# Forward pass of eight attention, expert, gated and fast-weight layers

A Trainium2 kernel in raw Bass, and a series of changes to it. Each change is traced through the code, then its result is given.

The kernel runs the layers listed in `RUN` on a resident activation `x`, with one hand-written instruction stream per engine and explicit semaphores between them. An attention layer handles eight groups of four heads; each group has twelve steps, four for query half `qh` 0 and eight for `qh` 1. Per step PE writes scores to banks 0 to 3, the scalar engine exponentiates them into `pbuf`, Pool masks the diagonal blocks, and PE accumulates the values product in bank 4. `out_copy` moves bank 4 to `oraw(qh)`, and the sync queue stores numerators to `num_d` and denominators to `den_d`, which are loaded again after the last group. `s.av_mm`, `s.o_sb`, `s.o_st0` and `s.o_st1` order the accumulation, the copy and the stores; `s.o_sb` starts at 1 and `s.o_st1` at 128.

## The inputs

The reference program's inputs, by name, type and shape:

~~~text
L0_attn_a_x: float32 [2, 1024, 128]
L0_attn_a_cpe1_w: float32 [128, 1, 3]
L0_attn_a_cpe1_b: float32 [128]
L0_attn_a_norm1_g: float32 [128]
L0_attn_a_norm1_b: float32 [128]
L0_attn_a_in_w: float32 [128, 128]
L0_attn_a_in_b: float32 [128]
L0_attn_a_actp_w: float32 [128, 128]
L0_attn_a_actp_b: float32 [128]
L0_attn_a_dwc_w: float32 [128, 1, 3]
L0_attn_a_dwc_b: float32 [128]
L0_attn_a_qk_w: float32 [128, 256]
L0_attn_a_qk_b: float32 [256]
L0_attn_a_lepe_w: float32 [128, 1, 3]
L0_attn_a_lepe_b: float32 [128]
L0_attn_a_out_w: float32 [128, 128]
L0_attn_a_out_b: float32 [128]
L0_attn_a_cpe2_w: float32 [128, 1, 3]
L0_attn_a_cpe2_b: float32 [128]
L0_attn_a_norm2_g: float32 [128]
L0_attn_a_norm2_b: float32 [128]
L0_attn_a_fc1_w: float32 [128, 512]
L0_attn_a_fc1_b: float32 [512]
L0_attn_a_fc2_w: float32 [512, 128]
L0_attn_a_fc2_b: float32 [128]
L0_attn_b_spectral_basis: float32 [2, 512, 32]
L0_attn_b_W_qkv: float32 [384, 128]
L0_attn_b_W_out: float32 [128, 128]
L0_attn_b_a: float32 []
L0_attn_b_b: float32 []
L0_attn_b_dt: float32 []
L0_ffn_w_switch: float32 [128, 8]
L0_ffn_b_switch: float32 [8]
L0_ffn_w1: float32 [8, 128, 512]
L0_ffn_b1: float32 [8, 512]
L0_ffn_w2: float32 [8, 512, 128]
L0_ffn_b2: float32 [8, 128]
L1_attn_a_wq: float32 [128, 128]
L1_attn_a_wk: float32 [128, 128]
L1_attn_a_wv: float32 [128, 128]
L1_attn_a_in_proj_w: float32 [384, 128]
L1_attn_a_in_proj_b: float32 [384]
L1_attn_a_out_w: float32 [128, 128]
L1_attn_a_out_b: float32 [128]
L1_attn_b_W0: float32 [128, 128]
L1_attn_b_A_init: float32 [128, 8]
L1_attn_b_B_init: float32 [8, 128]
L1_attn_b_log_lr: float32 [128]
L1_attn_b_Wq: float32 [128, 128]
L1_attn_b_Wk: float32 [128, 128]
L1_attn_b_Wv: float32 [128, 128]
L1_attn_b_Wo: float32 [128, 128]
L1_attn_b_Wg: float32 [128, 128]
L1_attn_b_ln_g: float32 [128]
L1_attn_b_ln_b: float32 [128]
L1_attn_b_ls_g: float32 [128]
L1_ffn_enc_W: float32 [128, 256]
L1_ffn_enc_b: float32 [256]
L1_ffn_s2c_W: float32 [256, 64]
L1_ffn_s2c_b: float32 [64]
L1_ffn_rW1: float32 [64, 64]
L1_ffn_rb1: float32 [64]
L1_ffn_rW2: float32 [64, 8]
L1_ffn_rb2: float32 [8]
L1_ffn_We1: float32 [8, 64, 128]
L1_ffn_be1: float32 [8, 128]
L1_ffn_We2: float32 [8, 128, 64]
L1_ffn_be2: float32 [8, 64]
L1_ffn_c2s_W: float32 [64, 256]
L1_ffn_c2s_b: float32 [256]
L1_ffn_dec_W: float32 [256, 128]
L1_ffn_dec_b: float32 [128]
L1_ffn_ln_g: float32 [128]
L1_ffn_ln_b: float32 [128]
~~~

## The kernel

This version passes the check below. Parts that the changes do not touch are left out, as marked.

~~~python
from contextlib import ExitStack
import concourse.bass as bass
from concourse import mybir
F32 = mybir.dt.float32
BF16 = mybir.dt.bfloat16
F16 = mybir.dt.float16
I32 = mybir.dt.int32
ALU = mybir.AluOpType
ACT = mybir.ActivationFunctionType
AX = mybir.AxisListType.X
RUN = ["mlla", "moe", "fhn", "moe", "causal", "gated", "fastw", "gated"]
P = 128
B, N, C = 2, 1024, 128
T = B * N
NT = T // P
CW = 512
NC = T // CW
TC = CW // P
H, D = 16, 8
NG = 4
GROUPS = B * NG
KT = N // P
E, CAP, HID = 8, 128, 512
SLOTS = E * CAP
M = 64
NEG = -1.0e30
UNITS = 12
MAXU = 48
RSQRT_SEED = 1597463007.0
COLS = [
    [("ident", 128), ("rot", 128), ("rotT", 128), ("blockm", 128), ("headm", 16),
     ("cpe1", 4), ("g1", 1), ("bn1", 1), ("inb", 1), ("actb", 1), ("dwc", 4), ("qb", 1), ("kb", 1), ("lepe", 4),
     ("outb", 1), ("cpe2", 4), ("g2", 1), ("bn2", 1), ("fc1b", 4), ("fc2b", 1),
     ("in", 128), ("actp", 128), ("qw", 128), ("kw", 128), ("ow", 128), ("fc1", 512), ("fc2", 512)],
# ... lines 35 to 44 left out
ROWS = [("bsw", 8), ("rev", 8), ("base", 8), ("b2", E * 128), ("rb2", 8), ("fing", 128), ("finb", 128), ("pos", N),
        ("vb", 128), ("one", 1)]
def places(cols, start=0):
    at = {}
    for name, width in cols:
        at[name] = (start, width)
        start += width
    return at, start
W_AT, W_END = {}, [0]
for _part in COLS:
    _a, _e = places(_part, W_END[-1])
    W_AT.update(_a)
    W_END.append(_e)
R_AT, R_WIDTH = places(ROWS)
K_AT, K_WIDTH = places([("cmask", P), ("fmask", P), ("tri", P), ("ones", P), ("iota", SLOTS), ("esel", E * P)])
TAB_AT, TAB_WIDTH = places([("cosT", N), ("sinT", N)])
SEMS = """k_in tab_in x_in w_in row_in dve_chain out_done
ln_tn uT u tokT tok y resT res
c1 lin silu xi xc v kq_relu kq_min kq_exp qk rden_den rden_ev kmean vtokT vtok gacc gev z_st z_ld z_rc z_fs z_fl
mnum att olin x2 x3 fc1 hid fc2
lg oh cum slot parts slotT slotrow slot_st slot_ld onehot disp xg h_mm h_act y_mm yparts st_oh comb
qkv_mm q_sb k_sb vt_mm v_sb v_st0 v_st1 hi mid lo qs_st rope_mm rope
pm_ld0 pm_ld1 pe_ld0 pe_ld1 rows_ld0 rows_ld1 mx_mm mx_red mx_fin mT m_sp st_mm pexp pmask av_mm o_sb o_st0 o_st1
fd_ld f_sig f_pre f_out f_st fb_ld oT ofin
w0x w0 lwk lks lerr lgrad lq lv lo1 lgm lwo
qk_mm ktokT ktok hi2 rs2 mid2 rs rope_t v_one mx_cmb m_pt x_dn ly0 lgs llr prep
e_mm e_sp s_mm cont r_mm th l_mm d12 sg gates gT gTs x_mm x_rl g_mm x_h a_mm a_sb c_mm c_sb dd_mm dd_sb""".split()
class Sems:
    pass
def build(nc, x_d, w_d, r_d, k_d, tab_d, out_d):
    with ExitStack() as ctx:
        def sb(name, shape, dt):
            return ctx.enter_context(nc.sbuf_tensor(name, shape, dt))
        s = Sems()
        s.__dict__.update({name: ctx.enter_context(nc.semaphore(name)) for name in SEMS})
        wt = sb("weights", [P, W_END[-1]], F32)
        rows = sb("rows", [P, R_WIDTH], F32)
        x = sb("x", [P, NT, C], F32)
        tn = sb("tn", [P, 2, NT, C], F32)
        u = sb("u", [P, T], F32)
        heap = sb("heap", [P, 10, T], F32)
        ps = ctx.enter_context(nc.psum_tensor("ps", [P, 8, CW], F32))
        st6 = sb("st6", [P, NT, 6], F32)
        sm = sb("sm", [P, 8, NT], F32)
        identb = sb("identb", [P, P], BF16)
        maskb = sb("maskb", [P, 2, P], BF16)
        mx = sb("mx", [P, 2, 2, 2, KT], F32)
        mneg = sb("mneg", [P, 32], F32)
        msp = sb("msp", [32, 2, 3, P], BF16)
        mrs = sb("mrs", [32, 2, P], F32)
        small = sb("small", [P, 64], F32)
        qs_d = nc.dram_tensor("qs", (GROUPS, 4, 48, N), BF16, kind="Internal").ap()
        ks_d = nc.dram_tensor("ks", (GROUPS, 4, 51, N), BF16, kind="Internal").ap()
        vs_d = nc.dram_tensor("vs", (GROUPS, P, KT * 128), F32, kind="Internal").ap()
        num_d = nc.dram_tensor("num", (GROUPS, 4, D, N), F32, kind="Internal").ap()
        den_d = nc.dram_tensor("den", (GROUPS, 4, N), F32, kind="Internal").ap()
        fac_d = nc.dram_tensor("fac", (GROUPS, 4, N), F32, kind="Internal").ap()
        trib = sb("trib", [P, P], BF16)
# ... lines 103 to 110 left out
        slot_d = nc.dram_tensor("slotrow", (NT, P), F16, kind="Internal").ap()
        def w(name, rows_=P):
            a, n = W_AT[name]
            return wt[0:rows_, a:a + n]
        def wc(name, j, n=P, rows_=P):
            a, _ = W_AT[name]
            return wt[0:rows_, a + j * n:a + j * n + n]
        def kw(name):
            a, n = K_AT[name]
            return heap[:, 0:2, :].rearrange("p a b -> p (a b)")[:, a:a + n]
        def row(name):
            a, n = R_AT[name]
            return rows[:, a:a + n]
        def A(k, a=0, b=T):
            return heap[:, k, a:b]
        def ch(c):
            return c * CW, (c + 1) * CW
        def halves(k):
            v = heap[:, k, :].bitcast(BF16)
            return v[:, 0:T], v[:, T:2 * T]
        def bank(b, a=0, e=CW):
            return ps[:, b, a:e]
        ident = w("ident")
        plan, ln, tr, tk, yy = [], 0, 0, 0, 0
        seen = {}
        for kind in RUN:
            plan.append((kind, seen.get(kind, 0), ln, tr, tk, yy))
            seen[kind] = seen.get(kind, 0) + 1
            ln += {"mlla": 3, "gated": 2, "fastw": 2}.get(kind, 1)
            tr += {"mlla": 3, "fastw": 2}.get(kind, 1)
            tk += {"mlla": 2, "gated": 1}.get(kind, 0)
            yy += 0 if kind == "gated" else 1
        attn_of = {}
        for kind in RUN:
            if kind in ("fhn", "causal"):
                attn_of[kind] = len(attn_of)
        block = ctx.enter_context(nc.Block())
        def pbuf(k):
            return heap[:, k, :].rearrange("p (j q) -> p j q", j=4)
        def qe(par):
            return halves(2 + par)[0].rearrange("p (j t) -> p j t", j=2)
        def ke(par):
            return halves(2 + par)[1].rearrange("p (j t) -> p j t", j=2)
        def qm(par):
            return halves(5 + par)[0].rearrange("p (j t) -> p j t", j=2)
        def km(par):
            return halves(5 + par)[1].rearrange("p (j t) -> p j t", j=2)
        def vst(par):
            return heap[:, 4, par * 1024:(par + 1) * 1024].rearrange("p (k j r) -> p k j r", k=KT, j=4)
        def oraw(h):
            return heap[:, 7, h * CW:(h + 1) * CW]
        QH, QMI = halves(2)
        QL, KH = halves(3)
        KMI, KL = halves(4)
        SPLITQ = [QH, QH, QMI, QMI, QH, QL]
        SPLITK = [KH, KMI, KH, KMI, KL, KH]
        def onehot(t):
            return heap[:, 3, :].bitcast(BF16).rearrange("p (k s) -> p k s", k=4)[:, t % 4, :]
        def back(e):
            return halves(7 + 2 * (e % 4 // 2))[e % 2]
        def hbuf(e):
            return heap[:, 6, 1024 + (e % 2) * CW:1024 + (e % 2) * CW + CW].rearrange("p (j q) -> p j q", j=4)
        def vp(k):
            return heap[:, 7 + k, :].rearrange("p (t h r) -> p t h r", t=TC, h=H)
        pm_ld, pe_ld, rows_ld = (s.pm_ld0, s.pm_ld1), (s.pe_ld0, s.pe_ld1), (s.rows_ld0, s.rows_ld1)
        v_st, o_st = (s.v_st0, s.v_st1), (s.o_st0, s.o_st1)
        def strips():
            k = 0
            for j2 in range(2):
                for qt in range(KT):
                    for kc in range(1 + qt // 4):
                        width = min(CW, (qt + 1) * P - kc * CW)
                        for jp in range(2):
                            yield k, jp, j2, qt, kc, width
                            k += 1
        STRIPS = list(strips())
        STEPS = [(qh, kt, max(0, kt - 4 * qh) * P) for qh in range(2) for kt in range(4 * qh + 4)]
        @block.sync
        def _(sp):
            sp.dma_start(x[:, :, :], x_d.rearrange("(t p) c -> p t c", p=P)).then_inc(s.x_in, 16)
            sp.dma_start(heap[:, 0:2, :].rearrange("p a b -> p (a b)")[:, 0:K_WIDTH], k_d).then_inc(s.k_in, 16)
            for k in range(3):
                sp.dma_start(wt[:, W_END[k]:W_END[k + 1]], w_d[:, W_END[k]:W_END[k + 1]]).then_inc(s.w_in, 16)
                if k == 0:
                    sp.dma_start(rows[:, :], r_d.partition_broadcast(P)).then_inc(s.row_in, 16)
            def mlla():
                sp.wait_ge(s.rden_ev, 4)
                for b in range(B):
# ... lines 199 to 208 left out
            def broadcast_fac(slot, done):
                for b in range(B):
                    heads = fac_d[b * NG:(b + 1) * NG].rearrange("g j t -> (g j) t").unsqueeze(1)
                    sp.dma_start(heap[:, slot, b * N:(b + 1) * N], heads.broadcast_to((H, D, N))).then_inc(done, 16)
            def moe(n):
                sp.wait_ge(s.slotrow, n + 1)
                sp.dma_start(slot_d, halves(8)[1].bitcast(F16)[0:NT, 0:P]).then_inc(s.slot_st, 16)
                sp.wait_ge(s.slot_st, 16 * (n + 1))
                sp.dma_start(halves(8)[0].bitcast(F16), slot_d.rearrange("t p -> (t p)").partition_broadcast(P)
                             ).then_inc(s.slot_ld, 16)
            def stage_exp(a, i, par):
                for jp in range(2):
                    r0 = 64 * jp
                    sp.dma_start(qe(par)[r0:r0 + 48], qs_d[i].rearrange("(j e) r t -> e r j t", e=2)[jp]
                                 ).then_inc(pe_ld[par], 16)
                    sp.dma_start(ke(par)[r0:r0 + 51], ks_d[i].rearrange("(j e) r t -> e r j t", e=2)[jp]
                                 ).then_inc(pe_ld[par], 16)
                sp.dma_start(heap[:, 4, par * 1024:(par + 1) * 1024], vs_d[i]).then_inc(pe_ld[par], 16)
                sp.wait_ge(s.m_sp, GROUPS * a + i + 1)
                for jp in range(2):
                    for k in range(3):
                        sp.dma_start(qe(par)[64 * jp + 48 + k:64 * jp + 49 + k],
                                     msp[16 * jp:16 * jp + 16, par, k, :]).then_inc(rows_ld[par], 16)
            def store_out(a, i):
                for qh in range(2):
                    sp.wait_ge(s.o_sb, 2 * (GROUPS * a + i) + (qh + 2))
                    for j in range(4):
                        sp.dma_start(num_d[i, j, :, qh * CW:(qh + 1) * CW], oraw(qh)[32 * j:32 * j + D]
                                     ).then_inc(o_st[qh], 16)
                        sp.dma_start(den_d[i, j:j + 1, qh * CW:(qh + 1) * CW], oraw(qh)[32 * j + D:32 * j + D + 1]
                                     ).then_inc(o_st[qh], 16)
            def attention(a):
                for c in range(NC):
                    b, k0 = c // 2, (c % 2) * TC
                    sp.wait_ge(s.v_sb, NC * a + c + 1)
                    for t in range(TC):
                        sp.dma_start(vs_d[b * NG:(b + 1) * NG, :, (k0 + t) * 128:(k0 + t + 1) * 128]
                                     .rearrange("g p r -> p g r"),
                                     heap[:, 7 + c % 2, t * 512:(t + 1) * 512].rearrange("p (g r) -> p g r", g=NG)
                                     ).then_inc(v_st[c % 2], 16)
                if a == 0:
                    sp.wait_ge(s.prep, 1)
                    for k in range(3):
                        sp.dma_start(ks_d[:, :, 48 + k, :].rearrange("i j t -> (i j) t"), orow[:, :]
                                     ).then_inc(s.qs_st, 16)
                sp.wait_ge(s.lo, 2 * (a + 1))
                for k in range(6):
                    for src, dst in ((SPLITQ[k], qs_d), (SPLITK[k], ks_d)):
                        for b in range(B):
                            sp.dma_start(dst[b * NG:(b + 1) * NG, :, 8 * k:8 * k + 8, :]
                                         .rearrange("g j d t -> (g j) d t"),
                                         src[:, b * N:(b + 1) * N]).then_inc(s.qs_st, 16)
                sp.wait_ge(s.qs_st, 16 * (3 + 24 * (a + 1)))
                for k in range(2):
                    sp.wait_ge(v_st[k], 16 * TC * 2 * (a + 1))
                stage_exp(a, 0, 0)
                stage_exp(a, 1, 1)
                with sp.Fori(0, GROUPS // 2 - 1) as it:
                    for par in range(2):
                        i = 2 * it + par
                        store_out(a, i)
                        sp.wait_ge(s.av_mm, UNITS * GROUPS * a + UNITS * (i + 1))
                        stage_exp(a, i + 2, par)
                for i in (GROUPS - 2, GROUPS - 1):
                    store_out(a, i)
                for k in range(2):
                    sp.wait_ge(o_st[k], 128 * (GROUPS * (a + 1) + k))
                sp.wait_ge(s.pm_ld0, 64 * 5 * (a + 1))
                sp.wait_ge(s.pm_ld1, 64 * 4 * (a + 1))
                sp.dma_start(A(5, 0, 256), den_d.rearrange("i j t -> (i j t)").rearrange("(p f) -> p f", p=P)
                             ).then_inc(s.fd_ld, 16)
                for b in range(B):
                    sp.dma_start(A(2, b * N, (b + 1) * N),
                                 num_d[b * NG:(b + 1) * NG].rearrange("g j d t -> (g j d) t")).then_inc(s.fd_ld, 16)
                sp.wait_ge(s.f_out, a + 1)
                sp.dma_start(fac_d.rearrange("i j t -> (i j t)").rearrange("(p f) -> p f", p=P),
                             A(5, 256, 512)).then_inc(s.f_st, 16)
                sp.wait_ge(s.f_st, 16 * (a + 1))
                broadcast_fac(3, s.fb_ld)
            for bi, (kind, n, ln0, tr0, tk0, y0) in enumerate(plan):
                if kind == "causal":
                    sp.wait_ge(s.res, NC * bi)
                    sp.dma_start(A(2), tab_d).then_inc(s.tab_in, 16)
                if kind == "mlla":
                    mlla()
                elif kind == "moe":
                    moe(n)
                elif kind in attn_of:
                    attention(attn_of[kind])
            nout = len(RUN)
            sp.wait_ge(s.res, NC * nout)
            sp.dma_start(out_d.rearrange("(t p) c -> p t c", p=P), x[:, :, :]).then_inc(s.out_done, 16)
            sp.wait_ge(s.out_done, 16)
        def chain(eng, sem):
            count = [0]
            def link(ins):
                count[0] += 1
                ins.then_inc(sem, 1)
                eng.wait_ge(sem, count[0])
            return link
        def bc(ap, shape):
            return ap.broadcast_to(shape)
        @block.tensor
        def _(pe):
            def ln_T(n, k):
                pe.wait_ge(s.u, NC * k)
                for c in range(NC):
                    pe.wait_ge(s.ln_tn, NC * n + c + 1)
                    for t in range(TC):
                        m = pe.transpose(bank(c, t * P, t * P + P), tn[:, n % 2, TC * c + t, :], ident)
                    m.then_inc(s.uT, 1)
            def tok_T(k, slot, ready, count):
                for c in range(NC):
                    pe.wait_ge(ready, count(c))
                    for t in range(TC):
                        a = (TC * c + t) * P
                        m = pe.transpose(bank(4 + c, t * P, t * P + P), A(slot, a, a + P), ident)
                    m.then_inc(s.tokT, 1)
            def res_T(k, slot):
                for c in range(NC):
                    pe.wait_ge(s.y, NC * k + c + 1)
                    for t in range(TC):
                        a = (TC * c + t) * P
                        m = pe.transpose(bank(4 + c, t * P, t * P + P), A(slot, a, a + P), ident)
                    m.then_inc(s.resT, 1)
            def mlla(n, ln0, tr0, tk0, y0):
                tok_T(tk0, 0, s.c1, lambda c: c // 2 + 1)
                ln_T(ln0 + 1, tr0 + 1)
# ... lines 337 to 387 left out
                def fc1(c):
                    for j in range(4):
                        if c:
                            pe.wait_ge(s.hid, 4 * (c - 1) + j + 1)
                        pe.matmul(bank(j), wc("fc1", j), A(1, *ch(c)), start=True, stop=True).then_inc(s.fc1, 1)
                def fc2(c):
                    for j in range(4):
                        pe.wait_ge(s.hid, 4 * c + j + 1)
                        m = pe.matmul(bank(4 + c), wc("fc2", j), A(6 + c % 2, j * CW, j * CW + CW),
                                      start=(j == 0), stop=(j == 3))
                    m.then_inc(s.fc2, 1)
# ... lines 399 to 403 left out
                res_T(y0, 8)
            def moe(n, ln0, tr0, tk0, y0):
                pe.wait_ge(s.u, NC * (tr0 + 1))
                for t in range(NT):
# ... lines 408 to 428 left out
                def up(e):
                    if e >= 2:
                        pe.wait_ge(s.h_act, 4 * (E * n + e - 1))
                    for j in range(4):
                        m = pe.matmul(bank(e % 2, j * P, j * P + P), wc("w1", 4 * e + j),
                                      A(4, e * CAP, e * CAP + CAP), start=True, stop=True)
                    m.then_inc(s.h_mm, 1)
                def down(e):
                    pe.wait_ge(s.h_act, 4 * (E * n + e + 1))
                    for j in range(4):
                        m = pe.matmul(bank(2 + e // 4, (e % 4) * P, (e % 4) * P + P), hbuf(e)[:, j, :],
                                      wc("w2", 4 * e + j), start=(j == 0), stop=(j == 3))
                    m.then_inc(s.y_mm, 1)
# ... lines 442 to 457 left out
            def attention(a, kind, tr0, y0):
                if kind == "fhn":
                    for c in range(NC):
                        pe.wait_ge(s.u, NC * tr0 + c + 1)
# ... lines 462 to 480 left out
                for c in range(NC):
                    pe.wait_ge(s.q_sb, NC * a + c + 1)
                    for t in range(TC):
                        k = (TC * c + t) * P
                        lhs = u[:, k:k + P] if kind == "fhn" else A(9, k, k + P)
                        m = pe.matmul(bank(c, t * P, t * P + P), lhs, w("fv" if kind == "fhn" else "pv"),
                                      start=True, stop=True)
                    m.then_inc(s.vt_mm, 1)
                pe.wait_ge(s.k_sb, NC * (a + 1))
                pe.wait_ge(s.v_sb, NC * (a + 1))
                def max_pair(g, par, k):
# ... lines 492 to 501 left out
                    if last:
                        for jp in range(2):
                            pe.matmul(bank(5 + (k + jp) % 3, width - P, width), identb[:, :],
                                      maskb[:, 0 if kind == "causal" else 1, :], start=False, stop=True,
                                      skip_group_check=True).then_inc(s.mx_mm, 1)
                def turn_max(g):
                    pe.wait_ge(s.mx_fin, g + 1)
                    pe.transpose(ps[0:32, 5, 0:P], mneg[:, :], ident).then_inc(s.mT, 1)
                    pe.wait_ge(s.m_sp, g + 1)
                def scores(g, par, k):
                    qh, kt, off = STEPS[k]
                    for j2 in range(2):
                        if k:
                            pe.wait_ge(s.pexp, 2 * UNITS * g + (2 * k + j2 - 1))
                        for jp in range(2):
                            m = pe.matmul(bank(2 * j2 + jp, 0, CW - off),
                                          ke(par)[64 * jp:64 * jp + 51, j2, kt * P:kt * P + P],
                                          qe(par)[64 * jp:64 * jp + 51, j2, qh * CW + off:qh * CW + CW],
                                          start=True, stop=True)
                        m.then_inc(s.st_mm, 1)
                def values(g, par, k):
                    qh, kt, off = STEPS[k]
                    if kt == 0:
                        pe.wait_ge(s.o_sb, 2 * g + (qh + 1))
                    if kt >= 4 * qh:
                        pe.wait_ge(s.pmask, 8 * g + (4 * qh + kt - 4 * qh + 1))
                    else:
                        pe.wait_ge(s.pexp, 2 * UNITS * g + (2 * k + 2))
                    for j in range(4):
                        m = pe.matmul(ps[32 * j:32 * j + 32, 4, off:CW], vst(par)[:, kt, j, :],
                                      pbuf(k % 2)[:, j, 0:CW - off], start=(kt == 0), stop=(kt >= 4 * qh),
                                      skip_group_check=True)
                    m.then_inc(s.av_mm, 1)
                def maxima(i, par):
                    g = GROUPS * a + i
                    pe.wait_ge(pm_ld[par], 64 * (5 - par) * a + 64)
                    for k in range(0, MAXU, 2):
                        max_pair(g, par, k)
                def group(it, par, turn, ahead):
                    g = GROUPS * a + 2 * it + par
                    r = GROUPS // 2 * a + it
                    pe.wait_ge(pe_ld[par], 80 * r + 80)
                    pe.wait_ge(rows_ld[par], 96 * r + 96)
                    scores(g, par, 0)
                    if turn:
                        turn_max(g + 1)
                    if ahead:
                        pe.wait_ge(pm_ld[par], 64 * ((5 - par) * a + it) + 128)
                    for k in range(UNITS):
                        if ahead:
                            max_pair(g + 2, par, 4 * k)
                        if k + 1 < UNITS:
                            scores(g, par, k + 1)
                        if ahead:
# ... lines 556 to 565 left out
                for c in range(NC):
                    pe.wait_ge(s.oT, NC * a + c + 1)
                    pe.matmul(bank(c), w("fo" if kind == "fhn" else "co"), A(4, *ch(c)),
                              start=True, stop=True).then_inc(s.ofin, 1)
                res_T(y0, 6)
            def gated(n, ln0, tr0, tk0, y0):
                for c in range(NC):
                    pe.wait_ge(s.u, NC * tr0 + NC)
# ... lines 574 to 614 left out
                def down(q):
                    c, e = q // E, q % E
                    pe.wait_ge(s.x_h, NC * E * n + q + 1)
                    m = pe.matmul(ps[0:M, 4 + c, :], wc("We2", e, M), A(6, (q % 4) * CW, (q % 4) * CW + CW),
                                  start=(e == 0), stop=False)
                    m.then_inc(s.x_dn, 1)
                    if e == E - 1:
                        pe.matmul(ps[0:M, 4 + c, :], w("be2", E), heap[0:E, 4, c * CW:c * CW + CW],
                                  start=False, stop=True).then_inc(s.a_mm, 1)
# ... lines 624 to 641 left out
                tok_T(tk0, 9, s.dd_sb, lambda c: NC * n + c + 1)
            def fastw(n, ln0, tr0, tk0, y0):
                ln_T(ln0 + 1, tr0 + 1)
                pe.matmul(bank(4, 0, P), w("AT", E), w("Bi", E), start=True, stop=True).then_inc(s.w0x, 1)
# ... lines 646 to 667 left out
            for kind, n, ln0, tr0, tk0, y0 in plan:
# ... lines 669 to 671 left out
                else:
                    {"mlla": mlla, "moe": moe, "gated": gated, "fastw": fastw}[kind](n, ln0, tr0, tk0, y0)
        @block.scalar
        def _(act):
            def fn(out, in_, f=ACT.Identity, bias=0.0, scale=1.0):
                return act.activation(out, in_, f, bias=bias, scale=scale)
            def ln_copy(k, dst, g=None, b=None):
                for c in range(NC):
                    act.wait_ge(s.uT, NC * k + c + 1)
                    if g is None:
                        fn(dst[:, c * CW:c * CW + CW], bank(c), ACT.Copy).then_inc(s.u, 1)
                    else:
                        fn(dst[:, c * CW:c * CW + CW], bank(c), bias=b, scale=g).then_inc(s.u, 1)
            def tok_copy(k, slot):
                for c in range(NC):
                    act.wait_ge(s.tokT, NC * k + c + 1)
                    fn(A(slot, *ch(c)), bank(4 + c), ACT.Copy).then_inc(s.tok, 1)
            def mlla(n, ln0, tr0, tk0, y0):
                tok_copy(tk0, 9)
                ln_copy(tr0 + 1, A(1), w("g1"), w("bn1"))
# ... lines 692 to 712 left out
                for c in range(NC):
                    for j in range(4):
# ... lines 715 to 717 left out
                        fn(A(6 + c % 2, j * CW, j * CW + CW), bank(j), ACT.Gelu, bias=wc("fc1b", j, 1)).then_inc(s.hid, 1)
            def moe(n, ln0, tr0, tk0, y0):
                rowsn = tn[:, ln0 % 2].rearrange("p t c -> p (t c)")
                act.wait_ge(s.ln_tn, NC * (ln0 + 1))
# ... lines 722 to 736 left out
            def attention(a, kind, tr0, y0):
                for c in range(NC):
                    act.wait_ge(s.qkv_mm, NC * a + c + 1)
                    if kind == "fhn":
                        fn(A(0, *ch(c)), bank(c), ACT.Copy, scale=float(D) ** -0.5).then_inc(s.q_sb, 1)
                    else:
                        fn(A(0, *ch(c)), bank(c), bias=small[:, 2:3], scale=float(D) ** -0.5).then_inc(s.q_sb, 1)
                act.wait_ge(s.q_sb, NC * (a + 1))
                fn(QH, A(0), ACT.Copy).then_inc(s.hi, 1)
                act.wait_ge(s.k_sb, NC * (a + 1))
                fn(KH, A(1), ACT.Copy).then_inc(s.hi, 1)
                act.wait_ge(s.rs, 2 * a + 1)
                fn(QMI, A(5), ACT.Copy).then_inc(s.mid, 1)
                act.wait_ge(s.rs, 2 * a + 2)
                fn(KMI, A(6), ACT.Copy).then_inc(s.mid, 1)
                def out_copy(g, qh):
                    act.wait_ge(s.av_mm, UNITS * g + (4 if qh == 0 else 12))
                    fn(oraw(qh), bank(4), ACT.Copy).then_inc(s.o_sb, 1)
                def group(i):
                    g = GROUPS * a + i
                    for k, (qh, kt, off) in enumerate(STEPS):
                        if k >= 2:
                            act.wait_ge(s.av_mm, UNITS * g + (k - 1))
                        for j2 in range(2):
                            act.wait_ge(s.st_mm, 2 * UNITS * g + (2 * k + j2 + 1))
                            fn(pbuf(k % 2)[:, 2 * j2:2 * j2 + 2, 0:CW - off], ps[:, 2 * j2:2 * j2 + 2, 0:CW - off],
                               ACT.Exp).then_inc(s.pexp, 1)
                        if k == 4:
                            out_copy(g, 0)
                    act.wait_ge(s.o_st1, 128 * g + 128)
                    out_copy(g, 1)
                    act.wait_ge(s.o_st0, 128 * g + 128)
                act.wait_ge(s.v_st0, 16 * TC * 2 * (a + 1))
                with act.Fori(0, GROUPS // 2) as it:
                    for par in range(2):
                        group(2 * it + par)
                if kind == "fhn":
                    act.wait_ge(s.f_pre, 1)
                    fn(A(5, 512, 768), A(5, 512, 768), ACT.Sigmoid, scale=10.0).then_inc(s.f_sig, 1)
                    act.wait_ge(s.f_pre, 2)
                    fn(A(5, 512, 768), A(5, 512, 768), ACT.Sigmoid).then_inc(s.f_sig, 1)
                for c in range(NC):
                    act.wait_ge(s.ofin, NC * a + c + 1)
                    if kind == "fhn":
                        fn(A(6, *ch(c)), bank(c), ACT.Copy).then_inc(s.y, 1)
                    else:
                        fn(A(6, *ch(c)), bank(c), bias=w("cob")).then_inc(s.y, 1)
            def gated(n, ln0, tr0, tk0, y0):
                for c in range(NC):
                    act.wait_ge(s.e_mm, NC * n + c + 1)
                    if c >= 2:
                        act.wait_ge(s.s_mm, NC * n + c - 1)
                    for hf in range(2):
# ... lines 790 to 809 left out
                for c in range(NC):
                    act.wait_ge(s.c_mm, NC * n + c + 1)
                    if c >= 2:
                        act.wait_ge(s.dd_mm, NC * n + c - 1)
                    for hf in range(2):
                        a = (2 * (c % 2) + hf) * CW
                        fn(A(8, a, a + CW), bank(2 * (c % 2) + hf), ACT.Sigmoid, bias=wc("c2sb", hf, 1)).then_inc(s.c_sb, 1)
                    act.wait_ge(s.dd_mm, NC * n + c + 1)
                    fn(A(9, *ch(c)), bank(4 + c), ACT.Sigmoid, bias=w("decb")).then_inc(s.dd_sb, 1)
                tok_copy(tk0, 0)
            def fastw(n, ln0, tr0, tk0, y0):
                act.wait_ge(s.w_in, 48)
                fn(small[:, 8:9], w("lr"), ACT.Exp).then_inc(s.llr, 1)
                ln_copy(tr0 + 1, A(0), w("lng"), w("lnb"))
                for c in range(NC):
                    act.wait_ge(s.lwk, c + 1)
                    fn(A(1, *ch(c)), bank(c), ACT.Copy).then_inc(s.lks, 1)
                for c in range(NC):
                    act.wait_ge(s.lv, c + 1)
                    fn(A(2, *ch(c)), bank(4 + c), ACT.Copy).then_inc(s.ly0, 1)
                for c in range(NC):
                    act.wait_ge(s.lgm, c + 1)
                    fn(A(7, *ch(c)), bank(c), ACT.Sigmoid).then_inc(s.lgs, 1)
            act.sem_inc(s.o_sb, 1)
            act.sem_inc(s.o_st1, 128)
            act.wait_ge(s.w_in, 48)
            for kind, n, ln0, tr0, tk0, y0 in plan:
                ln_copy(tr0, u)
                if kind in attn_of:
                    attention(attn_of[kind], kind, tr0, y0)
                else:
                    {"mlla": mlla, "moe": moe, "gated": gated, "fastw": fastw}[kind](n, ln0, tr0, tk0, y0)
        @block.vector
        def _(dve):
            link = chain(dve, s.dve_chain)
            TT, TS, STT = dve.tensor_tensor, dve.tensor_scalar, dve.scalar_tensor_tensor
            def ln(n, src, ready=None):
                dst = tn[:, n % 2]
                for t in range(NT):
                    if ready is not None and t % TC == 0:
                        dve.wait_ge(ready[0], ready[1] + t // TC + 1)
                    m = dve.bn_stats(st6[:, t, :], src[:, t, :])
                link(m)
                v, y, t0, mean = sm[:, 0, :], sm[:, 1, :], sm[:, 2, :], sm[:, 6, :]
                TT(t0, st6[:, :, 1], st6[:, :, 4], ALU.subtract)
                TT(mean, st6[:, :, 1], st6[:, :, 4], ALU.add)
                link(TT(v, st6[:, :, 2], st6[:, :, 5], ALU.add))
                link(TT(t0, t0, t0, ALU.mult))
# ... lines 858 to 870 left out
            def residual(k, bi):
                for c in range(NC):
                    dve.wait_ge(s.resT, NC * k + c + 1)
                    xs = x[:, TC * c:TC * c + TC, :]
                    TT(xs, xs, bank(4 + c).rearrange("p (t c) -> p t c", c=C), ALU.add).then_inc(s.res, 1)
                dve.wait_ge(s.res, NC * (bi + 1))
            def conv(dst, src, b, name, centre, sem):
# ... lines 878 to 884 left out
                else:
                    m.then_inc(sem, 1)
            def mlla(n, ln0, tr0, tk0, y0):
                for b in range(B):
                    dve.wait_ge(s.u, NC * tr0 + 2 * b + 2)
# ... lines 890 to 940 left out
            def first_max(lg, m, oh, cand, mc, out):
                v = lg.rearrange("p (t e) -> p t e", e=E)
                link(dve.tensor_reduce(m, v, AX, ALU.max))
                link(TT(oh.rearrange("p (t e) -> p t e", e=E), v, bc(m.unsqueeze(2), (P, NT, E)), ALU.is_equal))
                link(TT(cand.rearrange("p (t e) -> p t e", e=E), oh.rearrange("p (t e) -> p t e", e=E),
                        bc(row("rev").unsqueeze(1), (P, NT, E)), ALU.mult))
                link(dve.tensor_reduce(mc, cand.rearrange("p (t e) -> p t e", e=E), AX, ALU.max))
                return TT(out.rearrange("p (t e) -> p t e", e=E), cand.rearrange("p (t e) -> p t e", e=E),
                          bc(mc.unsqueeze(2), (P, NT, E)), ALU.is_equal)
            def moe(n, ln0, tr0, tk0, y0):
                v3 = lambda ap: ap.rearrange("p (t e) -> p t e", e=E)
                rowsn = tn[:, ln0 % 2].rearrange("p t c -> p (t c)")
# ... lines 953 to 997 left out
            def attention(a, kind, ln0, tr0, y0):
                if kind == "causal":
                    link(TS(small[:, 2:3], w("pqb"), float(D) ** -0.5, None, ALU.mult))
                    tmp = tn[:, (ln0 + 1) % 2].rearrange("p (k t) c -> p k (t c)", k=4)
# ... lines 1002 to 1012 left out
                for c in range(NC):
                    dve.wait_ge(s.qkv_mm, NC * a + c + 1)
                    if kind == "fhn":
                        dve.tensor_copy(A(1, *ch(c)), bank(4 + c)).then_inc(s.k_sb, 1)
                    else:
                        TS(A(1, *ch(c)), bank(4 + c), w("pkb"), None, ALU.add).then_inc(s.k_sb, 1)
                dve.wait_ge(s.v_one, a + 1)
                for c in range(NC):
# ... lines 1021 to 1023 left out
                    for t in range(TC):
                        src = bank(c, t * P, t * P + P).rearrange("p (h d) -> p h d", d=D)
                        if kind == "fhn":
                            m = dve.tensor_copy(vp(c % 2)[:, t, :, 0:D], src)
                        else:
# ... lines 1029 to 1039 left out
                def maxima(g):
                    for k, jp, j2, qt, kc, width in STRIPS:
                        dve.wait_ge(s.mx_mm, MAXU * g + (k + 1))
                        dve.tensor_reduce(mx[:, kc, jp, j2, qt:qt + 1], bank(5 + k % 3, 0, width), AX,
                                          ALU.max).then_inc(s.mx_red, 1)
                    dve.wait_ge(s.mx_red, MAXU * g + MAXU)
                    far, near = mx[:, 0, :, :, 4:KT], mx[:, 1, :, :, 4:KT]
                    TT(far, far, near, ALU.max).then_inc(s.mx_cmb, 1)
                    dve.wait_ge(s.mx_cmb, g + 1)
                    dve.wait_ge(s.mT, g)
                    TS(mneg[:, :], mx[:, 0].rearrange("p a b q -> p (a b q)"), -1.0, None,
                       ALU.mult).then_inc(s.mx_fin, 1)
                    dve.wait_ge(s.mx_fin, g + 1)
# ... lines 1053 to 1073 left out
                den, fac, t2, inp, scl, rec, e_, t7 = (f(k) for k in range(8))
                if kind == "causal":
                    dve.reciprocal(fac, den).then_inc(s.f_out, 1)
                else:
# ... lines 1078 to 1114 left out
                for c in range(NC):
                    TT(A(4, *ch(c)), A(2, *ch(c)), A(3, *ch(c)), ALU.mult).then_inc(s.oT, 1)
            def gated(n, ln0, tr0, tk0, y0, bi):
                v3 = lambda ap: ap.rearrange("p (t e) -> p t e", e=E)
                for c in range(NC):
# ... lines 1120 to 1155 left out
            def copy_cont(n, c):
                dve.wait_ge(s.a_mm, NC * n + c + 1)
                dve.tensor_copy(heap[0:M, 7, c * CW:c * CW + CW], ps[0:M, 4 + c, :]).then_inc(s.a_sb, 1)
            def fastw(n, ln0, tr0, tk0, y0):
                ln(ln0 + 1, tn[:, ln0 % 2])
                dve.wait_ge(s.w0x, 1)
# ... lines 1162 to 1203 left out
            for bi, (kind, n, ln0, tr0, tk0, y0) in enumerate(plan):
                ln(ln0, x[:, :, :])
                if kind in attn_of:
                    attention(attn_of[kind], kind, ln0, tr0, y0)
                elif kind == "gated":
                    gated(n, ln0, tr0, tk0, y0, bi)
                else:
                    {"mlla": mlla, "moe": moe, "fastw": fastw}[kind](n, ln0, tr0, tk0, y0)
                if kind != "gated":
                    residual(y0, bi)
        @block.gpsimd
        def _(pool):
            def mlla():
                for c in range(NC):
                    for k, (dst, src) in enumerate(((3, 9), (4, 8))):
                        pool.wait_ge(s.kq_exp, 2 * c + k + 1)
                        pool.tensor_tensor(A(dst, *ch(c)), A(dst, *ch(c)), A(src, *ch(c)), ALU.add).then_inc(s.qk, 1)
            def stage_max(i, par):
                for jp in range(2):
                    r0 = 64 * jp
                    pool.dma_start(qm(par)[r0:r0 + 48], qs_d[i].rearrange("(j e) r t -> e r j t", e=2)[jp]
                                   ).then_inc(pm_ld[par], 16)
                    pool.dma_start(km(par)[r0:r0 + 48], ks_d[i].rearrange("(j e) r t -> e r j t", e=2)[jp, 0:48]
                                   ).then_inc(pm_ld[par], 16)
            def attention(a, kind, ln0, tr0, bi):
                pool.wait_ge(s.ln_tn, NC * (ln0 + 1))
                pool.memset(heap[:, 7:9, :], 1.0).then_inc(s.v_one, 1)
                if kind == "causal":
                    tmp = tn[:, (ln0 + 1) % 2].rearrange("p (k t) c -> p k (t c)", k=4)
                    for k, slot in enumerate((5, 6, 9)):
# ... lines 1234 to 1243 left out
                def group(i, par, ahead):
# ... lines 1245 to 1248 left out
                    d = 0
                    for k, (qh, kt, off) in enumerate(STEPS):
                        if kt < 4 * qh:
                            continue
                        pool.wait_ge(s.pexp, 2 * UNITS * g + (2 * k + 2))
                        pool.nop(nofuse=True)
                        if kind == "fhn":
                            m = pool.memset(pbuf(k % 2)[64:P, :, 0:64], 0.0)
                        else:
                            m = pool.affine_select(out=pbuf(k % 2)[:, :, 0:P], in_=pbuf(k % 2)[:, :, 0:P],
                                                   compare_op=ALU.is_ge, fill=0.0, base=0,
                                                   pattern=[[0, 4], [1, P]], channel_multiplier=-1)
                        m.then_inc(s.pmask, 1)
                def ahead_of(i):
                    return (i + 3) % GROUPS
# ... lines 1264 to 1268 left out
            for bi, (kind, n, ln0, tr0, tk0, y0) in enumerate(plan):
                if kind == "mlla":
                    mlla()
                elif kind in attn_of:
                    attention(attn_of[kind], kind, ln0, tr0, bi)
def kernel(**inputs):
    import numpy as np
    import concourse.bacc as bacc
    from concourse.bass_utils import run_bass_kernel_spmd
    i = {k: np.asarray(v) for k, v in inputs.items()}
    m, h, f, q = "L0_attn_a_", "L0_attn_b_", "L0_ffn_", "L1_attn_a_"
# ... lines 1280 to 1295 left out
    def col(v):
        return v.reshape(-1, 1)
    def tiles(v, n):
        return v.reshape(n, P, -1).transpose(1, 0, 2).reshape(P, -1)
    def taps(wt, bias):
        return np.concatenate([wt.reshape(C, 3), col(bias)], 1)
    W = h + "W_qkv"
    ip, ib = i[q + "in_proj_w"], i[q + "in_proj_b"]
    cols = {
# ... lines 1305 to 1338 left out
        "esel": np.kron(np.tile(np.eye(E, dtype=f4), (3, 1)), np.ones((1, P), f4)),
# ... lines 1340 to 1359 left out
    x_d = nc.dram_tensor("x_in", x.shape, F32, kind="ExternalInput").ap()
    w_d = nc.dram_tensor("weights_in", weights.shape, F32, kind="ExternalInput").ap()
    r_d = nc.dram_tensor("rows_in", rows.shape, F32, kind="ExternalInput").ap()
    k_d = nc.dram_tensor("consts_in", consts.shape, F32, kind="ExternalInput").ap()
    tab_d = nc.dram_tensor("tables_in", tables.shape, F32, kind="ExternalInput").ap()
    out_d = nc.dram_tensor("out", (T, C), F32, kind="ExternalOutput").ap()
# ... lines 1366 to 1369 left out
~~~

## The check

Each version is built for the chip and then run in the instruction-level simulator with its race detector on. The run must end, and the outputs must be finite and agree with the reference within bounds. A version can fail by a data race (a PSUM bank conflict among them), a semaphore race, a deadlock, NaN or inf, wrong values, a read of memory that it has not written, or a refusal by the build. The simulator fills memory that was never written with NaN and refuses most reads of bytes that still belong to an earlier tile.

## Change 1, to the kernel above

~~~diff
--- before.py
+++ after.py
@@ -1,4 +1,5 @@
 from contextlib import ExitStack
+from types import SimpleNamespace
 import concourse.bass as bass
 from concourse import mybir
 F32 = mybir.dt.float32
@@ -69,14 +70,11 @@
 w0x w0 lwk lks lerr lgrad lq lv lo1 lgm lwo
 qk_mm ktokT ktok hi2 rs2 mid2 rs rope_t v_one mx_cmb m_pt x_dn ly0 lgs llr prep
 e_mm e_sp s_mm cont r_mm th l_mm d12 sg gates gT gTs x_mm x_rl g_mm x_h a_mm a_sb c_mm c_sb dd_mm dd_sb""".split()
-class Sems:
-    pass
 def build(nc, x_d, w_d, r_d, k_d, tab_d, out_d):
     with ExitStack() as ctx:
         def sb(name, shape, dt):
             return ctx.enter_context(nc.sbuf_tensor(name, shape, dt))
-        s = Sems()
-        s.__dict__.update({name: ctx.enter_context(nc.semaphore(name)) for name in SEMS})
+        s = SimpleNamespace(**{name: ctx.enter_context(nc.semaphore(name)) for name in SEMS})
         wt = sb("weights", [P, W_END[-1]], F32)
         rows = sb("rows", [P, R_WIDTH], F32)
         x = sb("x", [P, NT, C], F32)
@@ -529,7 +527,7 @@
                         pe.wait_ge(s.pexp, 2 * UNITS * g + (2 * k + 2))
                     for j in range(4):
                         m = pe.matmul(ps[32 * j:32 * j + 32, 4, off:CW], vst(par)[:, kt, j, :],
-                                      pbuf(k % 2)[:, j, 0:CW - off], start=(kt == 0), stop=(kt >= 4 * qh),
+                                      pbuf(k % 2)[:, j, 0:CW - off], start=(kt == 0), stop=(kt == 4 * qh + 3),
                                       skip_group_check=True)
                     m.then_inc(s.av_mm, 1)
                 def maxima(i, par):
~~~

The change replaces the `Sems` class with a `SimpleNamespace` and sets `stop` in `values` only at `kt == 4 * qh + 3` instead of at every diagonal step. Two things are to be checked: whether all columns of bank 4 are complete and readable when `out_copy` reads them, and whether each name in `SEMS` still resolves to its own semaphore through `s`.

For `qh` 0 the steps use `off` 0, 128, 256, 384; for `qh` 1 `off` is 0 through kt = 4 and then 128, 256, 384. The kt = 0 matmul has `start=True` and covers all 512 columns; later ones add to `off:CW`. The Trainium skill (PSUM — Partial Sum Buffer) states that the last-matmul flag behaves as no flag and that matmuls complete in program order. `s.av_mm` rises once per step, on the j = 3 matmul, so 12g + 4 and 12g + 12 in `out_copy` mean that steps (0, 3) and (1, 7) are complete. Those are also the steps that now carry `stop`, and `skip_group_check=True` stands on every matmul of `values`. All 512 columns are final and readable.

The same dict comprehension over `SEMS` now passes its entries as keyword arguments in place of `s.__dict__.update`. Each key is an identifier, each value comes from its own `nc.semaphore(name)` call in the same order, and lookups such as `s.o_sb` or `s.pm_ld0` are attribute reads as they were. Each name resolves to its own semaphore.

Verdict: it passes the check.

Result: the version passed the check.

## Change 2, on top of change 1

~~~diff
--- before.py
+++ after.py
@@ -527,7 +527,7 @@
                         pe.wait_ge(s.pexp, 2 * UNITS * g + (2 * k + 2))
                     for j in range(4):
                         m = pe.matmul(ps[32 * j:32 * j + 32, 4, off:CW], vst(par)[:, kt, j, :],
-                                      pbuf(k % 2)[:, j, 0:CW - off], start=(kt == 0), stop=(kt == 4 * qh + 3),
+                                      pbuf(k % 2)[:, j, 0:CW - off], start=(kt == 0), stop=(kt >= 4 * qh),
                                       skip_group_check=True)
                     m.then_inc(s.av_mm, 1)
                 def maxima(i, par):
~~~

The change sets `stop` in `values` at every step with `kt >= 4 * qh` instead of only at `kt == 4 * qh + 3`. Two things are to be checked: whether matmuls with `start=False` that follow a `stop=True` still accumulate into bank 4, and whether the `s.av_mm` counts in `out_copy` are reached only after the last matmul of each `qh`.

For `qh` 0 the kt = 0 matmul now has both `start` and `stop`, and kt = 1 to 3 follow with `start=False`. For `qh` 1, kt = 4 stops and kt = 5 to 7 follow. The Trainium skill (PSUM — Partial Sum Buffer) states that the last-matmul flag acts like no flag: written bits stay set until a first-matmul flag covers that bank and quadrant. Each j owns one 32-partition quadrant of bank 4. `scores` writes banks 0 to 3, `turn_max` writes bank 5, and the mask matmul writes `bank(5 + (k + jp) % 3, ...)`. The bits from kt = 0 survive, so the later matmuls still add.

`m.then_inc(s.av_mm, 1)` stands after the loop over j, so a step counts once, on its j = 3 matmul. The same page says that matmuls complete in program order. Steps 0 to 3 are `qh` 0 and steps 4 to 11 are `qh` 1, so 12g + 4 and 12g + 12 are reached only when kt = 3 and kt = 7 have finished. The flag does not enter these counts.

Verdict: it passes the check.

Result: the version passed the check.

## Change 3, on top of change 2

~~~diff
--- before.py
+++ after.py
@@ -270,7 +270,7 @@
                 for i in (GROUPS - 2, GROUPS - 1):
                     store_out(a, i)
                 for k in range(2):
-                    sp.wait_ge(o_st[k], 128 * (GROUPS * (a + 1) + k))
+                    sp.wait_ge(o_st[k], 128 * GROUPS * (a + 1))
                 sp.wait_ge(s.pm_ld0, 64 * 5 * (a + 1))
                 sp.wait_ge(s.pm_ld1, 64 * 4 * (a + 1))
                 sp.dma_start(A(5, 0, 256), den_d.rearrange("i j t -> (i j t)").rearrange("(p f) -> p f", p=P)
~~~

The change drops the `+ k` term from the wait on `o_st[k]` that precedes the loads from `den_d` and `num_d`, and keeps the initial increments of `s.o_sb` and `s.o_st1`. Two things are to be checked: whether the `s.o_st1` count implies that the last group's `qh == 1` stores have landed, and whether the `s.o_st0` count implies the same for `qh == 0`.

`act.sem_inc(s.o_st1, 128)` puts 128 on `s.o_st1` before any store. Each of the eight groups then posts 4 x 2 x 16 = 128 for its `qh` 1 stores, so in the first attention layer the full count is 128 + 1024 = 1152. The wait before the loads now asks for `128 * GROUPS * (a + 1)` = 1024, which the initial 128 and seven groups already supply. `group` shows how early that is: for g = 7 it waits for `128 * g + 128` = 1024 before `out_copy(g, 1)` runs, so the count is there before the last group's `qh` 1 stores are even issued.

For `s.o_st0` there is no initial increment. Eight groups post exactly 1024, so the k = 0 wait does imply that every `qh` 0 store has landed.

Between these waits and the loads SP checks only `s.pm_ld0` and `s.pm_ld1`, which count Pool's loads. The first load, into `A(5, 0, 256)`, reads all of `den_d` while group 7's `qh` 1 denominators may still be in flight; sharing SP's queue does not order their completion. The read of `den_d` races with that write, ahead of the `num_d` loads that have the same gap.

Verdict: it fails with a data race.

Result: the version failed with a data race.

~~~text
RaceCondition: Single-core race (core 0)
READ(den) without proper synchronization with prior op WRITE(den) that updates o_st1 to 1056, but this READ only waited on o_st1 >= 1024. Both are SDMA packets (numbered per (queue, engine) ring, over the whole run, in the order their producers registered them): prior is packets on HWDGE queue of SP (qSPDynamicHW) engines 0 (#266 on engine 0); current is packets on HWDGE queue of SP (qSPDynamicHW) engines 0,1,2,3,4,5,6,7,8,9,10,11,12,13,14,15 (#273 on engine 0): the two DMAs spray these bytes over their engines differently (or the simulator does not know which engine moves which byte of one of [cut]
[cut]
~~~

## Change 4, on top of change 2

~~~diff
--- before.py
+++ after.py
@@ -520,7 +520,7 @@
                 def values(g, par, k):
                     qh, kt, off = STEPS[k]
                     if kt == 0:
-                        pe.wait_ge(s.o_sb, 2 * g + (qh + 1))
+                        pe.wait_ge(s.o_sb, 2 * g + qh)
                     if kt >= 4 * qh:
                         pe.wait_ge(s.pmask, 8 * g + (4 * qh + kt - 4 * qh + 1))
                     else:
~~~

The change lowers by one the count of `s.o_sb` for which `values` waits at `kt == 0`, and keeps the initial increment of `s.o_sb`. Two things are to be checked: whether `out_copy(g, 0)` has read bank 4 before the `qh == 1` matmuls start there, and whether the previous group's `out_copy` with `qh == 1` has read it before the next group's `qh == 0` matmuls.

`STEPS[4]` is the first `qh` 1 step, with kt = 0. There `values` waits for `s.o_sb` at 2g + 1 and, since kt < 4, for `s.pexp` at 24g + 10. The initial increment plus two copies from each earlier group already make 2g + 1 before `out_copy(g, 0)`. The count 24g + 10 is the second `ACT.Exp` of step 4, and the scalar engine issues `out_copy(g, 0)` only after it, under `if k == 4`. Neither count includes that copy, already in group 0.

For the next group's `qh` 0 step the count 2g + 2 also precedes `out_copy(g, 1)`. That step additionally waits for `s.pmask` at 8(g + 1) + 1, which Pool posts after the first step's exponentials of group g + 1. Those follow `out_copy(g, 1)` on the scalar engine's strict FIFO queue, so this place stays ordered.

At the first place PE's `start=True` matmul for j = 0 writes partitions 0 to 31 of bank 4 while the copy may be reading all 128. The Trainium skill (PSUM — Partial Sum Buffer) names two engines on one bank and quadrant a collision.

Verdict: it fails with a data race.

Result: the version failed with a data race.

~~~text
PsumBankConflict: PSUM bank conflict (core 0): PE WRITE(ps) and the earlier Activation READ(ps) both use PSUM bank 4, partitions 0-31, and nothing orders them: the earlier instruction is Activation instruction #130 and engine PE is only synchronized with Activation instructions through #129. Two engines may not access one 2048-byte PSUM bank within the same 32-partition quadrant at the same time, reads included and whether or not their bytes overlap (here partitions 0-127 on Activation and 0-31 on PE): the bank is one single-ported RAM per partition and the hardware does not arbitrate. On trn2 the NEFF runs to completion and NRT reports TRAINIUM_NC_ERROR_TYPE_PSUM_COLLISION (NRT_EXEC_COMPLETED_WITH_ERR, code 1004), a colliding read can return corrupted data and a colliding Activation or DVE write is mostly dropped; measured for every pairing of a PE write, an Activation read or write and a DVE read or write in one block, clean across quadrants and across banks. Order the two with a semaphore wait, or put them on different banks. (neuron-cc's scheduler fences such pairs, in a pass concourse does not run; Tile serializes the accesses to each PSUM bank.)
[cut]
~~~

## Change 5, on top of change 2

~~~diff
--- before.py
+++ after.py
@@ -229,7 +229,7 @@
                                      msp[16 * jp:16 * jp + 16, par, k, :]).then_inc(rows_ld[par], 16)
             def store_out(a, i):
                 for qh in range(2):
-                    sp.wait_ge(s.o_sb, 2 * (GROUPS * a + i) + (qh + 2))
+                    sp.wait_ge(s.o_sb, 2 * (GROUPS * a + i) + qh + 1)
                     for j in range(4):
                         sp.dma_start(num_d[i, j, :, qh * CW:(qh + 1) * CW], oraw(qh)[32 * j:32 * j + D]
                                      ).then_inc(o_st[qh], 16)
~~~

The change lowers by one the count of `s.o_sb` for which `store_out` waits before its DMAs, and keeps the initial increment of `s.o_sb`. Two things are to be checked: whether `o_st[qh]` keeps `out_copy` from rewriting `oraw(qh)` before its stores finish, and whether the `s.o_sb` count implies that `out_copy` has written `oraw(qh)` before the DMAs to `num_d` and `den_d` read it.

Before `out_copy(g, 0)` the scalar engine's only count of `s.o_st0` is the one at the end of the previous group, 128g, which covers the stores of groups up to g - 1. Before `out_copy(g, 1)` the wait for 128g + 128 on `s.o_st1`, with its initial 128, covers the same groups. These waits protect `oraw(qh)` only if group g's own stores are issued after its copy; at group 0 no wait on `s.o_st0` precedes the copy at all.

That order rests on `s.o_sb`. The initial increment makes it 1, and after `out_copy(g, qh)` it is 2g + qh + 2. `store_out` now asks for 2g + qh + 1, one copy too few. For group 0 and `qh` 0 it asks for 1, which `act.sem_inc(s.o_sb, 1)` alone supplies.

SP can therefore issue the first `num_d` DMA, reading rows 0 to 7 of `oraw(0)`, before `out_copy(0, 0)`. The copy itself waits only for `s.av_mm` at 4 and then writes all 128 partitions of `oraw(0)`. Nothing orders that write against the DMA's read: the buffer races, and the store can carry what `heap[:, 7]` held earlier.

Verdict: it fails with a data race.

Result: the version failed with a data race.

~~~text
RaceCondition: Single-core race (core 0)
WRITE(heap) without proper synchronization with prior op READ(heap) that updates o_st0 to 16, but this WRITE only waited on o_st0 >= 0. The prior op is SDMA packets on HWDGE queue of SP (qSPDynamicHW) engines 0,1,2,3,4,5,6,7 (#79 on engine 0).
Prior Instruction I-164 :  SP DMACopy out=[dt.float32@num_set:R[SP_tmp_162][[1024, 8], [1, 512]], R64[SP_bcreg1_lo:SP_bcreg1_hi]] in=[dt.float32@heap_set+14336:[[20480, 8], [1, 512]], R64[SP_bcreg1_lo:SP_bcreg1_hi]] queue=qSPDynamicHW mode=Copy oob_is_err=True cce_op=AluOpType.bypass single_packet=False ant_dge_precooked=True  update:S[o_st0]+=16
[cut]
~~~
